# A change to a kernel

A Trainium2 kernel in raw Bass. Each change is traced through the code before it is run; then its result is given, and at the end why.

## The inputs

From the reference program:

~~~python
kernel_name = 'mk_decoder_postln_d1_seqx_r4_e05b19'
~~~

The reference program's inputs, by name, type and shape:

~~~text
x: float32 [16, 256, 256]
ctx_1024: float32 [16, 256, 256]
L0_attn_w_attn: float32 [256, 288]
L0_attn_w_proj: float32 [256, 256]
L0_xattn_Wq: float32 [256, 256]
L0_xattn_Wkv: float32 [256, 512]
L0_xattn_Wproj: float32 [256, 256]
L0_xattn_q_gamma: float32 [16]
L0_xattn_k_gamma: float32 [16]
L0_ffn_weights: float32 [256, 256]
L0_ffn_scale: float32 [256]
L0_ffn_bias: float32 [256]
~~~

## The kernel

This version passes the check below. Parts that the changes do not touch are left out, as marked.

~~~python
import concourse.bass as bass
import concourse.mybir as mybir
from contextlib import ExitStack
F32 = mybir.dt.float32
BF16 = mybir.dt.bfloat16
ALU = mybir.AluOpType
ACT = mybir.ActivationFunctionType
AX = mybir.AxisListType
P = 128
B, T, D = 16, 256, 256
H = 16
HD = D // H
TT = T // P
DC = D // P
HC = H // DC
PARTS = 3
Q_SLOTS = (0, 1, 0, 1, 0, 2)
K_SLOTS = (0, 0, 1, 1, 2, 0)
QK_ROWS = len(Q_SLOTS) * HD
ROWS = QK_ROWS + 2
SCALE = HD ** -0.5
LN_EPS = 1e-5
RMS_EPS = 1e-6
CLIP = 100.0
MASKED = -1e30
NBANK = 3
BANKED = {"wT", "xT", "qS", "kS", "vS", "maxS", "mS", "t1S", "t2S", "t3S", "cT", "kv", "kX", "x1T", "q", "qX",
          "maxX", "mX", "t1X", "t2X", "t3X", "x2T", "ffn"}
def spread(main, extra, after):
    out, n, gaps = list(main[:after]), 0, len(main) - after
    for j, step in enumerate(main[after:]):
        out.append(step)
        upto = (j + 1) * len(extra) // gaps
        out += extra[n:upto]
        n = upto
    return out
def attention(tag, chunks, lag):
    out, half = [], chunks // 2
    for n in range(chunks + 2):
        if n < chunks:
            out.append(("qk" + tag, n, lag))
        if n >= 2:
            out.append(("pv" + tag, n - 2, lag))
            if (n - 2) % half == half - 1:
                out.append(("ot" + tag, (n - 2) // half, lag))
    return out
SELF_CHUNKS, CROSS_CHUNKS = 6, 8
MAX_S, MAX_X = 12, 16
def schedule():
    part_a = spread(attention("S", SELF_CHUNKS, 0),
                    [("x2T", 0, 2)] + [("maxX", u, 1) for u in range(8)] + [("ffn", 0, 2)]
                    + [("maxX", u, 1) for u in range(8, MAX_X)] + [("ln3", 0, 2), ("mX", 0, 1)], 2)
    part_b = [("t1S", 0, 0), ("t1S", 1, 0), ("xT", 0, -1), ("t2S", 0, 0), ("qS", 0, -1), ("kS", 0, -1),
              ("t3S", 0, 0), ("vS", 0, -1), ("cT", 0, 0), ("ln1", 0, 0), ("kv", 0, 0), ("qS2", 0, -1), ("kv", 1, 0),
              ("kn", 0, 0)]
    part_c = spread(attention("X", CROSS_CHUNKS, 1),
                    [("x1T", 0, 0), ("q", 0, 0), ("qn", 0, 0)] + [("maxS", u, -1) for u in range(MAX_S)]
                    + [("mS", 0, -1)], 4)
    part_d = [("t1X", 0, 1), ("t1X", 1, 1), ("kX", 0, 0), ("t2X", 0, 1), ("qX", 0, 0), ("t3X", 0, 1),
              ("kX2", 0, 0), ("qX2", 0, 0), ("ln2", 0, 1), ("keep", 0, 0)]
    loads = [("load_res", 0, 0), ("load_x", 0, -1), ("load_ctx", 0, 0)]
    return loads + part_a + part_b + part_c + part_d
SCHEDULE = schedule()
LOOP_FROM, LOOP_TO = 3, B - 1
def active(i, lag):
    return 0 <= i - lag < B
def bank_uses():
    uses, n = {}, 0
    uses[(-1, "wT", 0)] = n
    n += 1
    for i in range(-1, B + 2):
        for step, k, lag in SCHEDULE:
            if step in BANKED and active(i, lag):
                uses[(i, step, k)] = n
                n += 1
    return uses
BANK_USES = bank_uses()
USES = sum(step in BANKED for step, _, _ in SCHEDULE)
assert USES % NBANK == 0
def plus(i, per, c):
    if isinstance(i, int):
        return i * per + c
    e = i if per == 1 else i * per
    return e + c if c > 0 else e - (-c) if c < 0 else e
def bank_at(i, step, k, back=0):
    if isinstance(i, int):
        n = BANK_USES.get((i - back, step, k))
        return (0, None) if n is None else (n % NBANK, n // NBANK)
    n = BANK_USES[(LOOP_FROM, step, k)]
    return n % NBANK, plus(i, USES // NBANK, n // NBANK - (LOOP_FROM + back) * (USES // NBANK))
SIGNALS = {
# ... lines 92 to 108 left out
def decoder_program(nc, x, ctx_in_d, w_attn, w_proj, wq, wkv, wproj, q_gamma, k_gamma, ffn_w, ffn_scale, ffn_bias,
                    out, spill):
    es = ExitStack()
    with es:
        def sb(name, shape, dt=F32):
            return es.enter_context(nc.sbuf_tensor(name, shape, dt))
        def pb(name, shape):
            return es.enter_context(nc.psum_tensor(name, shape, F32))
        def sem(name):
            return es.enter_context(nc.semaphore(name))
# ... lines 119 to 152 left out
        xT = sb("xT", [P, DC, T])
        ctxT = sb("ctxT", [P, DC, T])
        x1T = sb("x1T", [P, DC, T])
        x2T = sb("x2T", [P, DC, T])
        restS = sb("restS", [P, DC, T])
        partS = sb("partS", [P, DC, PARTS, T], BF16)
        restK = sb("restK", [HD, T])
        partK = sb("partK", [HD, PARTS, T], BF16)
        kvraw = sb("kvraw", [P, TT, 2 * D])
        qraw = sb("qraw", [P, TT, D])
# ... lines 163 to 169 left out
        partX = {n: sb(n + "_parts", [P, DC, PARTS, T], BF16) for n in "kq"}
        qaS = sb("qaS", [ROWS, H, T], BF16)
        kaS = sb("kaS", [ROWS, T], BF16)
        qaX = sb("qaX", [ROWS, H, T], BF16)
        kaX = sb("kaX", [ROWS, H, T], BF16)
        maxS = sb("maxS", [P, TT, H])
        maxX = sb("maxX", [P, TT, H])
# ... lines 177 to 183 left out
        ot = {n: sb("ot" + n, [P, 4, T]) for n in "SX"}
        rden = {n: sb("rden" + n, [P, TT, H]) for n in "SX"}
        on = {n: sb("on" + n, [P, TT, D]) for n in "SX"}
        onT = {n: sb("onT" + n, [P, DC, T]) for n in "SX"}
# ... lines 188 to 192 left out
        signal = {name: sem(name) for name in SIGNALS}
# ... lines 194 to 198 left out
        passed_sp = sem("passed_sp")
        passed_pool = sem("passed_pool")
        def some(i, lag):
            return not isinstance(i, int) or i >= lag
        def count(i, lag, name, k=None):
            per = SIGNALS[name]
            if isinstance(i, int) and i - lag >= B:
                return B * per
            return plus(i, per, (per if k is None else k) - lag * per)
        class Use:
            def __init__(self, bank, before):
                self.bank, self.n = work[bank], before
                self.filled, self.drained = filled[bank], drained[bank]
                self.used = not isinstance(before, int) or before > 0
            def __getitem__(self, at):
                return self.bank[at]
        def use(i, step, k, back=0):
            bank, before = bank_at(i, step, k, back)
            return None if before is None else Use(bank, before)
        def run(eng, steps):
            def iteration(i):
                for step, k, lag in SCHEDULE:
                    if step in steps and (not isinstance(i, int) or active(i, lag)):
                        steps[step](i, k, lag)
            for i in range(-1, LOOP_FROM):
                iteration(i)
            with eng.Fori(LOOP_FROM, LOOP_TO) as i:
                iteration(i)
            for i in range(LOOP_TO, B + 2):
                iteration(i)
# ... lines 229 to 231 left out
        def _(sp):
            def rows(i, lag):
                return bass.ds(plus(i, T, -lag * T), T) if not isinstance(i, int) else slice((i - lag) * T, (i - lag + 1) * T)
            def tokens(ap, i, lag):
                return ap[rows(i, lag), :].rearrange("(t p) d -> p t d", p=P)
            def load(i, lag, dst, src, name):
                sp.dma_start(dst[:, :, :], tokens(src, i, lag)).then_inc(signal[name], 16)
            sp.dma_start(x_in[:, :, :], tokens(x, 0, 0)).then_inc(signal["x_in"], 16)
            for dst, src in ((wa, w_attn), (wqx, wq), (wkvx, wkv), (wp, w_proj), (wpx, wproj), (wf_raw, ffn_w)):
                sp.dma_start(dst[:, :, :], src.rearrange("(c p) n -> p c n", p=P)).then_inc(weights_in, 16)
            for dst, src in ((qg, q_gamma), (kg, k_gamma)):
                for h in range(HC):
                    sp.dma_start(dst[h * HD:(h + 1) * HD, :], src.rearrange("(d a) -> d a", a=1)).then_inc(weights_in, 16)
            for dst, src in ((fscale, ffn_scale), (fbias, ffn_bias)):
                sp.dma_start(dst[:, :], src.partition_broadcast(P)).then_inc(weights_in, 16)
            def load_x(i, k, lag):
                if not (isinstance(i, int) and i - lag == 0):
                    last = use(i, "xT", 0, back=1)
                    if last:
                        sp.wait_ge(last.filled, last.n + 1)
                        sp.sem_inc(passed_sp, 1)
                    load(i, lag, x_in, x, "x_in")
            def load_ctx(i, k, lag):
                last = use(i, "cT", 0, back=1)
                if last:
                    sp.wait_ge(last.filled, last.n + 1)
                    sp.sem_inc(passed_sp, 1)
                load(i, lag, ctx, ctx_in_d, "ctx_in")
            def load_res(i, k, lag):
                source = use(i, "t3S", 0, back=1)
                if source:
                    sp.wait_ge(source.drained, source.n + 1)
                    sp.sem_inc(passed_sp, 1)
                load(i, lag, x_res, x, "x_res")
            def restack(i, lag, parts, tag, slots, dst):
                sp.wait_ge(signal[tag + "_low"], count(i, lag, tag + "_low"))
                sp.sem_inc(passed_sp, 1)
                if some(i, lag + 1):
                    sp.wait_ge(signal[tag + "_stacked"], count(i, lag + 1, tag + "_stacked"))
                    sp.sem_inc(passed_sp, 1)
                sp.dma_start(spill[tag].rearrange("(c p) m -> p c m", p=P),
                             parts[:, :, :, :].rearrange("p c a t -> p c (a t)")).then_inc(signal[tag + "_spilled"], 16)
                sp.wait_ge(signal[tag + "_spilled"], count(i, lag, tag + "_spilled"))
                sp.sem_inc(passed_sp, 1)
                src = spill[tag].rearrange("(h d) (a t) -> d h a t", d=HD, a=PARTS)
                for s, part in enumerate(slots):
                    sp.dma_start(dst[s * HD:(s + 1) * HD, :, :], src[:, :, part, :]).then_inc(signal[tag + "_stacked"], 16)
            def qS2(i, k, lag):
                sp.wait_ge(signal["kS_low"], count(i, lag, "kS_low"))
                sp.sem_inc(passed_sp, 1)
                if some(i, lag + 1):
                    sp.wait_ge(signal["scoresS"], count(i, lag + 1, "scoresS"))
                    sp.sem_inc(passed_sp, 1)
                for s, part in enumerate(K_SLOTS):
                    sp.dma_start(kaS[s * HD:(s + 1) * HD, :], partK[:, part, :]).then_inc(signal["kS_stacked"], 16)
                restack(i, lag, partS, "qS", Q_SLOTS, qaS)
            def kX2(i, k, lag):
                if some(i, lag + 1):
                    sp.wait_ge(signal["scoresX"], count(i, lag + 1, "scoresX"))
                    sp.sem_inc(passed_sp, 1)
                restack(i, lag, partX["k"], "kX", K_SLOTS, kaX)
            def qX2(i, k, lag):
                restack(i, lag, partX["q"], "qX", Q_SLOTS, qaX)
            def max_rows(i, lag, tag, neg, dst):
                source = use(i, "m" + tag, 0)
                sp.wait_ge(source.drained, source.n + 1)
                sp.sem_inc(passed_sp, 1)
                for part in range(2):
                    sp.dma_start(dst[QK_ROWS + part:QK_ROWS + part + 1, :, :], neg[:, part, :])\
                        .then_inc(signal[f"max{tag}_stacked"], 16)
            def mS(i, k, lag):
                if some(i, lag + 1):
                    sp.wait_ge(signal["scoresS"], count(i, lag + 1, "scoresS"))
                    sp.sem_inc(passed_sp, 1)
                max_rows(i, lag, "S", negS, qaS)
            def mX(i, k, lag):
                if some(i, lag + 1):
                    sp.wait_ge(signal["scoresX"], count(i, lag + 1, "scoresX"))
                    sp.sem_inc(passed_sp, 1)
                max_rows(i, lag, "X", negX, qaX)
            def ln3(i, k, lag):
                sp.wait_ge(signal["x3"], count(i, lag, "x3"))
                sp.sem_inc(passed_sp, 1)
                sp.dma_start(tokens(out, i, lag), x3[:, :, :]).then_inc(signal["stored"], 16)
            run(sp, {"load_x": load_x, "load_ctx": load_ctx, "load_res": load_res, "qS2": qS2, "kX2": kX2, "qX2": qX2,
                     "mS": mS, "mX": mX, "ln3": ln3})
            sp.wait_ge(signal["stored"], 16 * B)
        @block.tensor
        def _(pe):
            def transpose_tokens(i, step, src):
                w = use(i, step, 0)
                if w.used:
                    pe.wait_ge(w.drained, w.n)
                for c in range(DC):
                    for t in range(TT):
                        mm = pe.transpose(w[:, c * T + t * P:c * T + (t + 1) * P], src[:, t, c * P:(c + 1) * P], ident[:, :])
                mm.then_inc(w.filled, 1)
            def project_tokens(i, step, k, srcT, weights, tile_at):
                w = use(i, step, k)
                if w.used:
                    pe.wait_ge(w.drained, w.n)
                n = weights.shape[2]
                for t, col in tile_at.items():
                    for c in range(DC):
                        mm = pe.matmul(w[:, col:col + n], srcT[:, c, t * P:(t + 1) * P], weights[:, c, :],
                                       start=(c == 0), stop=(c == DC - 1))
                mm.then_inc(w.filled, 1)
            def xT_(i, k, lag):
                pe.wait_ge(signal["x_in"], count(i, lag, "x_in"))
                transpose_tokens(i, "xT", x_in)
            def qS(i, k, lag):
                source = use(i, "xT", 0)
                pe.wait_ge(source.drained, source.n + 1)
# ... lines 345 to 351 left out
                mm.then_inc(w.filled, 1)
            def kS(i, k, lag):
                w = use(i, "kS", 0)
                if w.used:
                    pe.wait_ge(w.drained, w.n)
                for c in range(DC):
                    mm = pe.matmul(w[0:HD, 0:T], wa[:, c, D:D + HD], xT[:, c, :], start=(c == 0), stop=(c == DC - 1))
                mm.then_inc(w.filled, 1)
            def vS(i, k, lag):
                project_tokens(i, "vS", 0, xT, wa[:, :, D + HD:D + 2 * HD], {0: 0, 1: HD})
            def maxS_(i, u, lag):
                if u == 0:
                    pe.wait_ge(signal["qS_stacked"], count(i, lag, "qS_stacked"))
# ... lines 365 to 393 left out
            def turn_max(i, step, last, src):
                source = use(i, *last)
                pe.wait_ge(source.drained, source.n + 1)
                w = use(i, step, 0)
                if w.used:
                    pe.wait_ge(w.drained, w.n)
                for t in range(TT):
                    mm = pe.matmul(w[0:H, t * P:(t + 1) * P], src[:, t, :], ident[:, :], start=True, stop=True)
                mm.then_inc(w.filled, 1)
            def score_slot(i, lag, tag, other, other_lag, n):
                if n >= 2:
                    pe.wait_ge(signal["exp" + tag], count(i, lag, "exp" + tag, n - 1))
                else:
                    if some(i, other_lag):
                        pe.wait_ge(signal["exp" + other], count(i, other_lag, "exp" + other))
                return score[n % 2]
# ... lines 410 to 472 left out
            def t1(tag):
                def step(i, t, lag):
                    pe.wait_ge(signal["ot" + tag], count(i, lag, "ot" + tag))
                    w = use(i, "t1" + tag, t)
                    if w.used:
                        pe.wait_ge(w.drained, w.n)
                    for g in range(4):
                        mm = pe.transpose(w[:, g * P:(g + 1) * P], ot[tag][:, g, t * P:(t + 1) * P], ident[:, :])
                    mm.then_inc(w.filled, 1)
                return step
            def t2(tag):
                def step(i, k, lag):
                    source = use(i, "t1" + tag, 1)
                    pe.wait_ge(source.drained, source.n + 1)
                    transpose_tokens(i, "t2" + tag, on[tag])
                return step
            def t3(tag, weights):
                def step(i, k, lag):
                    source = use(i, "t2" + tag, 0)
                    pe.wait_ge(source.drained, source.n + 1)
                    project_tokens(i, "t3" + tag, 0, onT[tag], weights, {0: 0, 1: D})
                return step
            def cT(i, k, lag):
                pe.wait_ge(signal["ctx_in"], count(i, lag, "ctx_in"))
                transpose_tokens(i, "cT", ctx)
            def kv(i, t, lag):
                source = use(i, "cT", 0)
                pe.wait_ge(source.drained, source.n + 1)
                project_tokens(i, "kv", t, ctxT, wkvx, {t: 0})
            def kX(i, k, lag):
                pe.wait_ge(signal["k_norm"], count(i, lag, "k_norm"))
                transpose_tokens(i, "kX", normed["k"])
            def x1T_(i, k, lag):
                pe.wait_ge(signal["x1"], count(i, lag, "x1"))
                transpose_tokens(i, "x1T", x1)
            def q_(i, k, lag):
                source = use(i, "x1T", 0)
                pe.wait_ge(source.drained, source.n + 1)
                project_tokens(i, "q", 0, x1T, wqx, {0: 0, 1: D})
            def qX(i, k, lag):
                pe.wait_ge(signal["q_norm"], count(i, lag, "q_norm"))
                transpose_tokens(i, "qX", normed["q"])
            def x2T_(i, k, lag):
                pe.wait_ge(signal["x2"], count(i, lag, "x2"))
                transpose_tokens(i, "x2T", x2)
            def ffn(i, k, lag):
                source = use(i, "x2T", 0)
                pe.wait_ge(source.drained, source.n + 1)
                project_tokens(i, "ffn", 0, x2T, wfT, {0: 0, 1: D})
# ... lines 522 to 528 left out
                                      ident[:, :])
            mm.then_inc(filled[0], 1)
            run(pe, {"xT": xT_, "qS": qS, "kS": kS, "vS": vS, "maxS": maxS_, "maxX": maxX_,
                     "mS": lambda i, k, lag: turn_max(i, "mS", ("maxS", MAX_S - 1), maxS),
                     "mX": lambda i, k, lag: turn_max(i, "mX", ("maxX", MAX_X - 1), maxX),
                     "qkS": qkS, "qkX": qkX, "pvS": pvS, "pvX": pvX, "t1S": t1("S"), "t1X": t1("X"),
                     "t2S": t2("S"), "t2X": t2("X"), "t3S": t3("S", wp), "t3X": t3("X", wpx), "cT": cT, "kv": kv,
                     "kX": kX, "x1T": x1T_, "q": q_, "qX": qX, "x2T": x2T_, "ffn": ffn})
        @block.scalar
        def _(act):
            def flat(tile):
                return tile[:, :, :].rearrange("p c t -> p (c t)")
            def turned(step, dst, reader, reader_k=0):
                def emit(i, k, lag):
                    last = use(i, reader, reader_k, back=1)
                    if last:
                        act.wait_ge(last.filled, last.n + 1)
                    w = use(i, step, 0)
                    act.wait_ge(w.filled, w.n + 1)
                    act.activation(flat(dst), w[:, :], ACT.Copy).then_inc(w.drained, 1)
                return emit
            def kv(i, t, lag):
                if some(i, lag + 1):
                    act.wait_ge(signal["k_norm"], count(i, lag + 1, "k_norm"))
                    act.wait_ge(signal["v_placed"], count(i, lag + 1, "v_placed"))
                w = use(i, "kv", t)
                act.wait_ge(w.filled, w.n + 1)
                act.activation(kvraw[:, t, :], w[:, :], ACT.Copy).then_inc(w.drained, 1)
            def q_(i, k, lag):
                if some(i, lag + 1):
                    act.wait_ge(signal["q_norm"], count(i, lag + 1, "q_norm"))
                w = use(i, "q", 0)
                act.wait_ge(w.filled, w.n + 1)
                act.activation(flat(qraw), w[:, :], ACT.Copy).then_inc(w.drained, 1)
            def qS(i, k, lag):
                w = use(i, "qS", 0)
                act.wait_ge(w.filled, w.n + 1)
                if some(i, lag + 1):
                    act.wait_ge(signal["qS_spilled"], count(i, lag + 1, "qS_spilled"))
                act.activation(partS[:, :, 0, :], w[:, :].rearrange("p (c t) -> p c t", c=DC), ACT.Copy)\
                    .then_inc(signal["qS_high"], 1)
            def kS(i, k, lag):
                w = use(i, "kS", 0)
                act.wait_ge(w.filled, w.n + 1)
                if some(i, lag + 1):
                    act.wait_ge(signal["kS_stacked"], count(i, lag + 1, "kS_stacked"))
                act.activation(partK[:, 0, :], w[0:HD, 0:T], ACT.Copy).then_inc(signal["kS_high"], 1)
            def vS(i, k, lag):
                if some(i, lag + 1):
                    act.wait_ge(signal["pvS"], count(i, lag + 1, "pvS"))
                w = use(i, "vS", 0)
                act.wait_ge(w.filled, w.n + 1)
                act.wait_ge(ones_set, 5)
                act.activation(vaS[:, :, 0:HD], w[:, 0:TT * HD].rearrange("p (t d) -> p t d", t=TT), ACT.Copy)\
                    .then_inc(w.drained, 1)
                source = use(i, "qS", 0)
                act.wait_ge(source.drained, source.n + 1)
                act.activation(partS[:, :, 1, :], restS[:, :, :], ACT.Copy).then_inc(signal["qS_mid"], 1)
                source = use(i, "kS", 0)
                act.wait_ge(source.drained, source.n + 1)
                act.activation(partK[:, 1, :], restK[:, :], ACT.Copy).then_inc(signal["kS_mid"], 1)
            def neg_high(tag, neg):
                def emit(i, k, lag):
                    w = use(i, "m" + tag, 0)
                    act.wait_ge(w.filled, w.n + 1)
                    if some(i, lag + 1):
                        act.wait_ge(signal[f"max{tag}_stacked"], count(i, lag + 1, f"max{tag}_stacked"))
                    act.activation(neg[:, 0, :], w[0:H, 0:T], ACT.Copy, scale=-1.0)\
                        .then_inc(signal[f"max{tag}_high"], 1)
                return emit
            def expS(i, n, lag):
                act.wait_ge(signal["scoresS"], count(i, lag, "scoresS", n + 1))
                if some(i, lag + 1):
                    act.wait_ge(signal["pvS"], count(i, lag + 1, "pvS", n // 3 + 1))
                if n % 3 < 2:
                    g = 2 * (n // 3) + n % 3
# ... lines 605 to 609 left out
            def expX(i, n, lag):
                act.wait_ge(signal["scoresX"], count(i, lag, "scoresX", n + 1))
                if some(i, lag + 1):
                    act.wait_ge(signal["pvX"], count(i, lag + 1, "pvX", n // 4 + 1))
                g, kt = n // 2, n % 2
                act.activation(ptX[:, kt, 4 * g:4 * g + 4, :].rearrange("p h q -> p (h q)"), score[n % 2][:, :],
                               ACT.Exp, scale=SCALE).then_inc(signal["expX"], 1)
            def otev(tag):
                def emit(i, half, lag):
                    act.wait_ge(signal["pv" + tag], count(i, lag, "pv" + tag, half + 1))
                    last = use(i, "t1" + tag, 1, back=1)
                    if last:
                        act.wait_ge(last.filled, last.n + 1)
                    act.activation(ot[tag][:, 2 * half:2 * half + 2, :].rearrange("p g t -> p (g t)"), out_bank[:, :],
                                   ACT.Copy).then_inc(signal["ot" + tag], 1)
                return emit
            def square(n, src, step, last_k):
                def emit(i, k, lag):
                    source = use(i, step, last_k)
                    act.wait_ge(source.drained, source.n + 1)
                    if some(i, lag + 1):
                        act.wait_ge(signal[n + "_ss"], count(i, lag + 1, n + "_ss"))
                    act.activation(squares[n][:, :, :], src, ACT.Square).then_inc(signal[n + "_sq"], 1)
                return emit
            def parts(n, gamma):
                def emit(i, k, lag):
                    w = use(i, n + "X", 0)
                    act.wait_ge(w.filled, w.n + 1)
                    if some(i, lag + 1):
                        act.wait_ge(signal[n + "X_low"], count(i, lag + 1, n + "X_low"))
                    act.activation(full[n][:, :, :].rearrange("p c t -> p (c t)"), w[:, :], ACT.Copy,
                                   scale=gamma[:, 0:1]).then_inc(w.drained, 1)
                    source = use(i, n + "X", 0)
                    act.wait_ge(source.drained, source.n + 1)
                    if some(i, lag + 1):
                        act.wait_ge(signal[n + "X_spilled"], count(i, lag + 1, n + "X_spilled"))
                    act.activation(partX[n][:, :, 0, :], full[n][:, :, :], ACT.Copy).then_inc(signal[n + "X_high"], 1)
                return emit
            def mid(n):
                def emit(i, k, lag):
                    act.wait_ge(signal[n + "X_rest"], count(i, lag, n + "X_rest"))
                    act.activation(partX[n][:, :, 1, :], restX[n][:, :, :], ACT.Copy).then_inc(signal[n + "X_mid"], 1)
                return emit
            act.wait_ge(weights_in, n_weights)
            act.wait_ge(filled[0], 1)
            act.activation(wfT[:, :, :].rearrange("p c o -> p (c o)"), work[0][:, :], ACT.Copy).then_inc(drained[0], 1)
            run(act, {
                "xT": turned("xT", xT, "vS"), "qS": qS, "kS": kS, "vS": vS,
                "cT": turned("cT", ctxT, "kv", 1), "kv": kv, "kn": square("k", kvraw[:, :, 0:D], "kv", 1),
                "kX": parts("k", kg), "kX2": mid("k"), "qX": parts("q", qg), "qX2": mid("q"),
                "x1T": turned("x1T", x1T, "q"), "q": q_, "qn": square("q", qraw[:, :, :], "q", 0),
                "x2T": turned("x2T", x2T, "ffn"),
                "t2S": turned("t2S", onT["S"], "t3S"), "t2X": turned("t2X", onT["X"], "t3X"),
                "mS": neg_high("S", negS), "mX": neg_high("X", negX),
                "qkS": expS, "qkX": expX, "otS": otev("S"), "otX": otev("X"),
            })
        @block.vector
        def _(dve):
            dve.memset(halfpow[:, :], -0.5).then_inc(ones_set, 1)
            dve.memset(kaS[QK_ROWS:ROWS, :], 1.0).then_inc(ones_set, 1)
            dve.memset(kaX[QK_ROWS:ROWS, :, :].rearrange("p h t -> p (h t)"), 1.0).then_inc(ones_set, 1)
            dve.memset(vaS[:, :, :], 1.0).then_inc(ones_set, 1)
            dve.memset(vaX[:, :, :, :].rearrange("p t h d -> p (t h d)"), 1.0).then_inc(ones_set, 1)
            dve.wait_ge(weights_in, n_weights)
            dve.tensor_scalar(wf_ge[:, :, :], wf_raw[:, :, :], 0.0, 2.0, ALU.is_ge, ALU.mult).then_inc(sign_set, 1)
            dve.wait_ge(sign_set, 1)
            dve.tensor_scalar(wf_sign[:, :, :], wf_ge[:, :, :], -1.0, None, ALU.add).then_inc(sign_set, 1)
            def qS(i, k, lag):
                w = use(i, "qS", 0)
                dve.wait_ge(w.filled, w.n + 1)
                dve.wait_ge(signal["qS_high"], count(i, lag, "qS_high"))
                if some(i, lag + 1):
                    dve.wait_ge(signal["qS_low"], count(i, lag + 1, "qS_low"))
                dve.tensor_tensor(restS[:, :, :], w[:, :].rearrange("p (c t) -> p c t", c=DC), partS[:, :, 0, :],
                                  ALU.subtract).then_inc(w.drained, 1)
            def kS(i, k, lag):
                w = use(i, "kS", 0)
                dve.wait_ge(w.filled, w.n + 1)
                dve.wait_ge(signal["kS_high"], count(i, lag, "kS_high"))
                if some(i, lag + 1):
                    dve.wait_ge(signal["kS_low"], count(i, lag + 1, "kS_low"))
                dve.tensor_tensor(restK[:, :], w[0:HD, 0:T], partK[:, 0, :], ALU.subtract).then_inc(w.drained, 1)
            def vS(i, k, lag):
                dve.wait_ge(signal["qS_mid"], count(i, lag, "qS_mid"))
                dve.tensor_tensor(partS[:, :, 2, :], restS[:, :, :], partS[:, :, 1, :], ALU.subtract)\
                    .then_inc(signal["qS_low"], 1)
                dve.wait_ge(signal["kS_mid"], count(i, lag, "kS_mid"))
                dve.tensor_tensor(partK[:, 2, :], restK[:, :], partK[:, 1, :], ALU.subtract)\
                    .then_inc(signal["kS_low"], 1)
            def maxS_(i, u, lag):
                if u == 0:
                    last = use(i, "mS", 0, back=1)
                    if last:
                        dve.wait_ge(last.filled, last.n + 1)
                w = use(i, "maxS", u)
                dve.wait_ge(w.filled, w.n + 1)
# ... lines 706 to 708 left out
                else:
                    dve.tensor_reduce(maxS[:, 0, 4 * (u - 8):4 * (u - 8) + 4], w[:, :].rearrange("p (h k) -> p h k", h=4),
                                      AX.X, ALU.max).then_inc(w.drained, 1)
            def maxX_(i, u, lag):
                if u == 0:
                    last = use(i, "mX", 0, back=1)
                    if last:
                        dve.wait_ge(last.filled, last.n + 1)
                w = use(i, "maxX", u)
                dve.wait_ge(w.filled, w.n + 1)
# ... lines 719 to 721 left out
            def neg_low(tag, neg):
                def emit(i, k, lag):
                    w = use(i, "m" + tag, 0)
                    dve.wait_ge(w.filled, w.n + 1)
                    dve.wait_ge(signal[f"max{tag}_high"], count(i, lag, f"max{tag}_high"))
                    if some(i, lag + 1):
                        dve.wait_ge(signal[f"max{tag}_stacked"], count(i, lag + 1, f"max{tag}_stacked"))
                    dve.scalar_tensor_tensor(neg[:, 1, :], w[0:H, 0:T], -1.0, neg[:, 0, :], ALU.mult, ALU.subtract)\
                        .then_inc(w.drained, 1)
                return emit
            def normalise(tag):
                def emit(i, t, lag):
                    w = use(i, "t1" + tag, t)
                    dve.wait_ge(w.filled, w.n + 1)
                    last = use(i, "t2" + tag, 0, back=1)
                    if last:
                        dve.wait_ge(last.filled, last.n + 1)
                    o = w[:, :].rearrange("p (h e) -> p h e", e=2 * HD)
                    dve.reciprocal(rden[tag][:, t, :], o[:, :, HD]).then_inc(signal["rden" + tag], 1)
                    dve.wait_ge(signal["rden" + tag], count(i, lag, "rden" + tag, t + 1))
                    dve.tensor_tensor(on[tag][:, t, :].rearrange("p (h d) -> p h d", d=HD), o[:, :, 0:HD],
                                      rden[tag][:, t, :].unsqueeze(2).to_broadcast([P, H, HD]), ALU.mult)\
                        .then_inc(w.drained, 1)
                return emit
            def moments(i, lag, n, src):
                for t in range(TT):
                    dve.bn_stats(stats[n][:, t, :], src[:, t, :]).then_inc(signal[f"ln{n}_stats"], 1)
                for t in range(TT):
                    dve.wait_ge(signal[f"ln{n}_stats"], count(i, lag, f"ln{n}_stats", t + 1))
                    dve.sem_inc(passed_dve, 1)
                    dve.bn_aggr(mv[n][:, t, :], stats[n][:, t, :]).then_inc(signal[f"ln{n}_aggr"], 1)
            def residual(tag, n, total, res, res_ready):
                def emit(i, k, lag):
                    w = use(i, "t3" + tag, 0)
                    dve.wait_ge(w.filled, w.n + 1)
                    dve.wait_ge(signal[res_ready], count(i, lag, res_ready))
                    if some(i, lag + 1):
                        dve.wait_ge(signal[f"x{n}"], count(i, lag + 1, f"x{n}"))
                    dve.tensor_tensor(total[:, :, :].rearrange("p t d -> p (t d)"), w[:, :],
                                      res[:, :, :].rearrange("p t d -> p (t d)"), ALU.add).then_inc(w.drained, 1)
                    dve.wait_ge(w.drained, w.n + 1)
                    moments(i, lag, n, total)
                return emit
            def apply_norm(i, lag, n, src, dst):
                dve.wait_ge(signal[f"ln{n}_rstd"], count(i, lag, f"ln{n}_rstd"))
                for t in range(TT):
                    dve.tensor_scalar(dst[:, t, :], src[:, t, :], mv[n][:, t, 0:1], rstd[n][:, t:t + 1],
                                      ALU.subtract, ALU.mult).then_inc(signal[f"x{n}"], 1)
            def ln1(i, k, lag):
                if some(i, lag + 1):
                    dve.wait_ge(signal["x1_kept"], count(i, lag + 1, "x1_kept"))
                last = use(i, "x1T", 0, back=1)
                if last:
                    dve.wait_ge(last.filled, last.n + 1)
                apply_norm(i, lag, 1, sum1, x1)
            def ln2(i, k, lag):
                if some(i, lag + 1):
                    dve.wait_ge(signal["f_sum"], count(i, lag + 1, "f_sum"))
                apply_norm(i, lag, 2, sum2, x2)
            def ln3(i, k, lag):
                if some(i, lag + 1):
                    dve.wait_ge(signal["stored"], count(i, lag + 1, "stored"))
                apply_norm(i, lag, 3, sum3, x3)
            def sum_squares(n):
                def emit(i, k, lag):
                    dve.wait_ge(signal[n + "_sq"], count(i, lag, n + "_sq"))
                    if some(i, lag + 1):
                        dve.wait_ge(signal[n + "_ms"], count(i, lag + 1, n + "_ms"))
                    dve.tensor_reduce(ss[n][:, :], squares[n][:, :, :].rearrange("p t (h d) -> p (t h) d", d=HD), AX.X,
                                      ALU.add).then_inc(signal[n + "_ss"], 1)
                return emit
            def rms(n, src, step):
                def emit(i, k, lag):
                    dve.wait_ge(signal[n + "_rs"], count(i, lag, n + "_rs"))
                    last = use(i, step, 0, back=1)
                    if last:
                        dve.wait_ge(last.filled, last.n + 1)
                    dve.tensor_tensor(normed[n][:, :, :].rearrange("p t (h d) -> p t h d", d=HD),
                                      src.rearrange("p t (h d) -> p t h d", d=HD),
                                      rs[n][:, :].rearrange("p (t h) -> p t h", t=TT).unsqueeze(3)
                                      .to_broadcast([P, TT, H, HD]), ALU.mult).then_inc(signal[n + "_norm"], 1)
                return emit
            def rest(n):
                def emit(i, k, lag):
                    dve.wait_ge(signal[n + "X_high"], count(i, lag, n + "X_high"))
                    dve.tensor_tensor(restX[n][:, :, :], full[n][:, :, :], partX[n][:, :, 0, :], ALU.subtract)\
                        .then_inc(signal[n + "X_rest"], 1)
                return emit
            def low(n):
                def emit(i, k, lag):
                    dve.wait_ge(signal[n + "X_mid"], count(i, lag, n + "X_mid"))
                    dve.tensor_tensor(partX[n][:, :, 2, :], restX[n][:, :, :], partX[n][:, :, 1, :], ALU.subtract)\
                        .then_inc(signal[n + "X_low"], 1)
                return emit
            def ffn(i, k, lag):
                w = use(i, "ffn", 0)
                dve.wait_ge(w.filled, w.n + 1)
# ... lines 819 to 821 left out
                                  fscale[:, :].unsqueeze(1).to_broadcast([P, TT, D]), ALU.mult).then_inc(w.drained, 1)
                source = use(i, "ffn", 0)
                dve.wait_ge(source.drained, source.n + 1)
                dve.tensor_tensor(f2[:, :, :], f1[:, :, :], fbias[:, :].unsqueeze(1).to_broadcast([P, TT, D]),
                                  ALU.add).then_inc(signal["f_bias"], 1)
                dve.wait_ge(signal["f_bias"], count(i, lag, "f_bias"))
                dve.tensor_scalar(f3[:, :, :], f2[:, :, :], -CLIP, CLIP, ALU.max, ALU.min).then_inc(signal["f_clip"], 1)
                dve.wait_ge(signal["f_clip"], count(i, lag, "f_clip"))
                dve.tensor_tensor(sum3[:, :, :], f3[:, :, :], x2[:, :, :], ALU.add).then_inc(signal["f_sum"], 1)
                dve.wait_ge(signal["f_sum"], count(i, lag, "f_sum"))
                moments(i, lag, 3, sum3)
            run(dve, {
                "qS": qS, "kS": kS, "vS": vS, "maxS": maxS_, "maxX": maxX_,
                "mS": neg_low("S", negS), "mX": neg_low("X", negX), "t1S": normalise("S"), "t1X": normalise("X"),
                "t3S": residual("S", 1, sum1, x_res, "x_res"), "t3X": residual("X", 2, sum2, x1_res, "x1_kept"),
                "ln1": ln1, "ln2": ln2, "ln3": ln3,
                "kn": sum_squares("k"), "qn": sum_squares("q"),
                "kX": lambda i, k, lag: (rms("k", kvraw[:, :, 0:D], "kX")(i, k, lag), rest("k")(i, k, lag)),
                "qX": lambda i, k, lag: (rms("q", qraw[:, :, :], "qX")(i, k, lag), rest("q")(i, k, lag)),
                "kX2": low("k"), "qX2": low("q"), "ffn": ffn,
            })
        @block.gpsimd
        def _(pool):
            def gate():
                pool.sem_inc(passed_pool, 1)
# ... lines 847 to 867 left out
            def inverse_root(i, lag, n):
                pool.wait_ge(signal[n + "_ss"], count(i, lag, n + "_ss"))
                if some(i, lag + 1):
                    pool.wait_ge(signal[n + "_rs"], count(i, lag + 1, n + "_rs"))
                gate()
                pool.tensor_scalar(ms[n][:, :], ss[n][:, :], 1.0 / HD, RMS_EPS, ALU.mult, ALU.add)\
                    .then_inc(signal[n + "_ms"], 1)
                if some(i, lag + 1):
                    pool.wait_ge(signal[n + "_norm"], count(i, lag + 1, n + "_norm"))
                pool.wait_ge(signal[n + "_ms"], count(i, lag, n + "_ms"))
                pool.tensor_tensor(rs[n][:, :], ms[n][:, :], halfpow[:, :], ALU.pow).then_inc(signal[n + "_rs"], 1)
            def kn(i, k, lag):
                inverse_root(i, lag, "k")
            def place_v(i, k, lag):
                if some(i, lag + 1):
                    pool.wait_ge(signal["pvX"], count(i, lag + 1, "pvX"))
                source = use(i, "kv", 1)
                pool.wait_ge(source.drained, source.n + 1)
                for t in range(TT):
                    gate()
                    pool.tensor_copy(vaX[:, t, :, 0:HD], kvraw[:, t, D:2 * D].rearrange("p (h d) -> p h d", d=HD))\
                        .then_inc(signal["v_placed"], 1)
            def rstd_of(n):
                def emit(i, lag):
                    pool.wait_ge(signal[f"ln{n}_aggr"], count(i, lag, f"ln{n}_aggr"))
                    if some(i, lag + 1):
                        pool.wait_ge(signal[f"ln{n}_rstd"], count(i, lag + 1, f"ln{n}_rstd"))
                    gate()
                    pool.tensor_scalar(ve[n][:, :], mv[n][:, :, 1], LN_EPS, None, ALU.add)\
                        .then_inc(signal[f"ln{n}_var"], 1)
                    if some(i, lag + 1):
                        pool.wait_ge(signal["x%d" % n], count(i, lag + 1, "x%d" % n))
                    pool.wait_ge(signal[f"ln{n}_var"], count(i, lag, f"ln{n}_var"))
                    pool.tensor_tensor(rstd[n][:, :], ve[n][:, :], halfpow[:, 0:TT], ALU.pow)\
                        .then_inc(signal[f"ln{n}_rstd"], 1)
                return emit
            def keep_x1(i, lag):
                pool.wait_ge(signal["x1"], count(i, lag, "x1"))
                source = use(i, "t3X", 0)
                if source:
                    pool.wait_ge(source.drained, source.n + 1)
                gate()
                pool.tensor_copy(x1_res[:, :, :], x1[:, :, :]).then_inc(signal["x1_kept"], 1)
            run(pool, {
                "qkS": mask, "t3S": lambda i, k, lag: rstd_of(1)(i, lag), "kn": kn,
                "qn": lambda i, k, lag: inverse_root(i, lag, "q"),
                "kX2": place_v,
                "t3X": lambda i, k, lag: rstd_of(2)(i, lag),
                "ffn": lambda i, k, lag: rstd_of(3)(i, lag),
                "keep": lambda i, k, lag: keep_x1(i, lag),
            })
_IN = ["x", "ctx_1024", "L0_attn_w_attn", "L0_attn_w_proj", "L0_xattn_Wq", "L0_xattn_Wkv", "L0_xattn_Wproj",
       "L0_xattn_q_gamma", "L0_xattn_k_gamma", "L0_ffn_weights", "L0_ffn_scale", "L0_ffn_bias"]
def build(nc):
    shapes = {"x": [B * T, D], "ctx_1024": [B * T, D], "L0_attn_w_attn": [D, D + 2 * HD], "L0_attn_w_proj": [D, D],
              "L0_xattn_Wq": [D, D], "L0_xattn_Wkv": [D, 2 * D], "L0_xattn_Wproj": [D, D], "L0_xattn_q_gamma": [HD],
              "L0_xattn_k_gamma": [HD], "L0_ffn_weights": [D, D], "L0_ffn_scale": [D], "L0_ffn_bias": [D]}
    ins = [nc.dram_tensor("in_" + n, shapes[n], F32, kind="ExternalInput").ap() for n in _IN]
    out = nc.dram_tensor("out", [B * T, D], F32, kind="ExternalOutput").ap()
    spill = {tag: nc.dram_tensor("spill_" + tag, [D, PARTS * T], BF16, kind="Internal").ap()
             for tag in ("qS", "kX", "qX")}
    decoder_program(nc, *ins, out, spill)
# ... lines 930 to 942 left out
~~~

## The check

Each version is built for the chip and then run in the instruction-level simulator with its race detector on. The run must end, and the outputs must be finite and agree with the reference within bounds. A version can fail by a data race, a semaphore race, a deadlock, NaN or inf, wrong values, a read of memory that it has not written, or a refusal by the build. The simulator fills memory that was never written with NaN and refuses most reads of bytes that still belong to an earlier tile.

## Change 1, to the kernel above

~~~diff
--- before.py
+++ after.py
@@ -24,42 +24,33 @@
 CLIP = 100.0
 MASKED = -1e30
 NBANK = 3
+SELF_CHUNKS, CROSS_CHUNKS = 6, 8
+MAX_S, MAX_X = 12, 16
+LAG = {
+    "load_x": -1, "xT": -1, "qS": -1, "kS": -1, "vS": -1, "qS2": -1, "qS3": -1, "maxS": -1, "mS": -1,
+    "load_res": 0, "qkS": 0, "pvS": 0, "otS": 0, "t1S": 0, "t2S": 0, "t3S": 0, "ln1": 0,
+    "load_ctx": 0, "cT": 0, "kv": 0, "kn": 0, "kX": 0, "kX2": 0, "kX3": 0, "vX": 0,
+    "x1T": 0, "q": 0, "qn": 0, "qX": 0, "qX2": 0, "qX3": 0,
+    "keep": 1, "maxX": 1, "mX": 1, "qkX": 1, "pvX": 1, "otX": 1,
+    "t1X": 2, "t2X": 2, "t3X": 2, "ln2": 2, "x2T": 2, "ffn": 2, "ln3": 2,
+}
 BANKED = {"wT", "xT", "qS", "kS", "vS", "maxS", "mS", "t1S", "t2S", "t3S", "cT", "kv", "kX", "x1T", "q", "qX",
           "maxX", "mX", "t1X", "t2X", "t3X", "x2T", "ffn"}
-def spread(main, extra, after):
-    out, n, gaps = list(main[:after]), 0, len(main) - after
-    for j, step in enumerate(main[after:]):
-        out.append(step)
-        upto = (j + 1) * len(extra) // gaps
-        out += extra[n:upto]
-        n = upto
+ORDER = """
+load_res load_x load_ctx
+qkS:0 qkS:1 t1X:0 t1X:1 qkS:2 xT pvS:0 t2X cT qkS:3 pvS:1 qS kS t3X vS qkS:4 qS2 pvS:2 otS:0 kv:0 ln2 maxX:0 maxX:1
+kv:1 qkS:5 x2T maxX:2 maxX:3 pvS:3 maxX:4 maxX:5 kn qS3 ffn maxX:6 maxX:7 pvS:4 maxX:8 maxX:9 pvS:5 maxX:10
+maxX:11 otS:1 maxX:12 maxX:13 ln3 maxX:14 maxX:15 kX kX2 mX
+t1S:0 t1S:1 qkX:0 qkX:1 t2S qkX:2 pvX:0 t3S keep maxS:0 maxS:1 maxS:2 ln1 qkX:3 pvX:1 maxS:3 maxS:4 x1T qkX:4 pvX:2
+maxS:5 q qn qkX:5 pvX:3 otX:0 maxS:6 maxS:7 qkX:6 pvX:4 maxS:8 maxS:9 qkX:7 pvX:5 qX qX2 kX3 qX3 maxS:10 maxS:11
+pvX:6 mS pvX:7 otX:1 vX
+"""
+def schedule():
+    out = []
+    for item in ORDER.split():
+        step, _, k = item.partition(":")
+        out.append((step, int(k or 0), LAG[step]))
     return out
-def attention(tag, chunks, lag):
-    out, half = [], chunks // 2
-    for n in range(chunks + 2):
-        if n < chunks:
-            out.append(("qk" + tag, n, lag))
-        if n >= 2:
-            out.append(("pv" + tag, n - 2, lag))
-            if (n - 2) % half == half - 1:
-                out.append(("ot" + tag, (n - 2) // half, lag))
-    return out
-SELF_CHUNKS, CROSS_CHUNKS = 6, 8
-MAX_S, MAX_X = 12, 16
-def schedule():
-    part_a = spread(attention("S", SELF_CHUNKS, 0),
-                    [("x2T", 0, 2)] + [("maxX", u, 1) for u in range(8)] + [("ffn", 0, 2)]
-                    + [("maxX", u, 1) for u in range(8, MAX_X)] + [("ln3", 0, 2), ("mX", 0, 1)], 2)
-    part_b = [("t1S", 0, 0), ("t1S", 1, 0), ("xT", 0, -1), ("t2S", 0, 0), ("qS", 0, -1), ("kS", 0, -1),
-              ("t3S", 0, 0), ("vS", 0, -1), ("cT", 0, 0), ("ln1", 0, 0), ("kv", 0, 0), ("qS2", 0, -1), ("kv", 1, 0),
-              ("kn", 0, 0)]
-    part_c = spread(attention("X", CROSS_CHUNKS, 1),
-                    [("x1T", 0, 0), ("q", 0, 0), ("qn", 0, 0)] + [("maxS", u, -1) for u in range(MAX_S)]
-                    + [("mS", 0, -1)], 4)
-    part_d = [("t1X", 0, 1), ("t1X", 1, 1), ("kX", 0, 0), ("t2X", 0, 1), ("qX", 0, 0), ("t3X", 0, 1),
-              ("kX2", 0, 0), ("qX2", 0, 0), ("ln2", 0, 1), ("keep", 0, 0)]
-    loads = [("load_res", 0, 0), ("load_x", 0, -1), ("load_ctx", 0, 0)]
-    return loads + part_a + part_b + part_c + part_d
 SCHEDULE = schedule()
 LOOP_FROM, LOOP_TO = 3, B - 1
 def active(i, lag):
@@ -263,20 +254,30 @@
                     sp.wait_ge(source.drained, source.n + 1)
                     sp.sem_inc(passed_sp, 1)
                 load(i, lag, x_res, x, "x_res")
-            def restack(i, lag, parts, tag, slots, dst):
-                sp.wait_ge(signal[tag + "_low"], count(i, lag, tag + "_low"))
-                sp.sem_inc(passed_sp, 1)
-                if some(i, lag + 1):
-                    sp.wait_ge(signal[tag + "_stacked"], count(i, lag + 1, tag + "_stacked"))
+            def spilling(tag, parts):
+                def emit(i, k, lag):
+                    sp.wait_ge(signal[tag + "_low"], count(i, lag, tag + "_low"))
                     sp.sem_inc(passed_sp, 1)
-                sp.dma_start(spill[tag].rearrange("(c p) m -> p c m", p=P),
-                             parts[:, :, :, :].rearrange("p c a t -> p c (a t)")).then_inc(signal[tag + "_spilled"], 16)
-                sp.wait_ge(signal[tag + "_spilled"], count(i, lag, tag + "_spilled"))
-                sp.sem_inc(passed_sp, 1)
-                src = spill[tag].rearrange("(h d) (a t) -> d h a t", d=HD, a=PARTS)
-                for s, part in enumerate(slots):
-                    sp.dma_start(dst[s * HD:(s + 1) * HD, :, :], src[:, :, part, :]).then_inc(signal[tag + "_stacked"], 16)
-            def qS2(i, k, lag):
+                    if some(i, lag + 1):
+                        sp.wait_ge(signal[tag + "_stacked"], count(i, lag + 1, tag + "_stacked"))
+                        sp.sem_inc(passed_sp, 1)
+                    sp.dma_start(spill[tag].rearrange("(c p) m -> p c m", p=P),
+                                 parts[:, :, :, :].rearrange("p c a t -> p c (a t)"))\
+                        .then_inc(signal[tag + "_spilled"], 16)
+                return emit
+            def stacking(tag, slots, dst, scores):
+                def emit(i, k, lag):
+                    if some(i, lag + 1):
+                        sp.wait_ge(signal[scores], count(i, lag + 1, scores))
+                        sp.sem_inc(passed_sp, 1)
+                    sp.wait_ge(signal[tag + "_spilled"], count(i, lag, tag + "_spilled"))
+                    sp.sem_inc(passed_sp, 1)
+                    src = spill[tag].rearrange("(h d) (a t) -> d h a t", d=HD, a=PARTS)
+                    for s, part in enumerate(slots):
+                        sp.dma_start(dst[s * HD:(s + 1) * HD, :, :], src[:, :, part, :])\
+                            .then_inc(signal[tag + "_stacked"], 16)
+                return emit
+            def qS3(i, k, lag):
                 sp.wait_ge(signal["kS_low"], count(i, lag, "kS_low"))
                 sp.sem_inc(passed_sp, 1)
                 if some(i, lag + 1):
@@ -284,14 +285,7 @@
                     sp.sem_inc(passed_sp, 1)
                 for s, part in enumerate(K_SLOTS):
                     sp.dma_start(kaS[s * HD:(s + 1) * HD, :], partK[:, part, :]).then_inc(signal["kS_stacked"], 16)
-                restack(i, lag, partS, "qS", Q_SLOTS, qaS)
-            def kX2(i, k, lag):
-                if some(i, lag + 1):
-                    sp.wait_ge(signal["scoresX"], count(i, lag + 1, "scoresX"))
-                    sp.sem_inc(passed_sp, 1)
-                restack(i, lag, partX["k"], "kX", K_SLOTS, kaX)
-            def qX2(i, k, lag):
-                restack(i, lag, partX["q"], "qX", Q_SLOTS, qaX)
+                stacking("qS", Q_SLOTS, qaS, "scoresS")(i, k, lag)
             def max_rows(i, lag, tag, neg, dst):
                 source = use(i, "m" + tag, 0)
                 sp.wait_ge(source.drained, source.n + 1)
@@ -313,8 +307,9 @@
                 sp.wait_ge(signal["x3"], count(i, lag, "x3"))
                 sp.sem_inc(passed_sp, 1)
                 sp.dma_start(tokens(out, i, lag), x3[:, :, :]).then_inc(signal["stored"], 16)
-            run(sp, {"load_x": load_x, "load_ctx": load_ctx, "load_res": load_res, "qS2": qS2, "kX2": kX2, "qX2": qX2,
-                     "mS": mS, "mX": mX, "ln3": ln3})
+            run(sp, {"load_x": load_x, "load_ctx": load_ctx, "load_res": load_res, "qS2": spilling("qS", partS),
+                     "qS3": qS3, "kX2": spilling("kX", partX["k"]), "kX3": stacking("kX", K_SLOTS, kaX, "scoresX"),
+                     "qX2": spilling("qX", partX["q"]), "qX3": stacking("qX", Q_SLOTS, qaX, "scoresX"), "mS": mS, "mX": mX, "ln3": ln3})
             sp.wait_ge(signal["stored"], 16 * B)
         @block.tensor
         def _(pe):
@@ -538,9 +533,9 @@
         def _(act):
             def flat(tile):
                 return tile[:, :, :].rearrange("p c t -> p (c t)")
-            def turned(step, dst, reader, reader_k=0):
-                def emit(i, k, lag):
-                    last = use(i, reader, reader_k, back=1)
+            def copy_out(step, dst, product, product_k=0):
+                def emit(i, k, lag):
+                    last = use(i, product, product_k, back=1)
                     if last:
                         act.wait_ge(last.filled, last.n + 1)
                     w = use(i, step, 0)
@@ -654,12 +649,12 @@
             act.wait_ge(filled[0], 1)
             act.activation(wfT[:, :, :].rearrange("p c o -> p (c o)"), work[0][:, :], ACT.Copy).then_inc(drained[0], 1)
             run(act, {
-                "xT": turned("xT", xT, "vS"), "qS": qS, "kS": kS, "vS": vS,
-                "cT": turned("cT", ctxT, "kv", 1), "kv": kv, "kn": square("k", kvraw[:, :, 0:D], "kv", 1),
+                "xT": copy_out("xT", xT, "vS"), "qS": qS, "kS": kS, "vS": vS,
+                "cT": copy_out("cT", ctxT, "kv", 1), "kv": kv, "kn": square("k", kvraw[:, :, 0:D], "kv", 1),
                 "kX": parts("k", kg), "kX2": mid("k"), "qX": parts("q", qg), "qX2": mid("q"),
-                "x1T": turned("x1T", x1T, "q"), "q": q_, "qn": square("q", qraw[:, :, :], "q", 0),
-                "x2T": turned("x2T", x2T, "ffn"),
-                "t2S": turned("t2S", onT["S"], "t3S"), "t2X": turned("t2X", onT["X"], "t3X"),
+                "x1T": copy_out("x1T", x1T, "q"), "q": q_, "qn": square("q", qraw[:, :, :], "q", 0),
+                "x2T": copy_out("x2T", x2T, "ffn"),
+                "t2S": copy_out("t2S", onT["S"], "t3S"), "t2X": copy_out("t2X", onT["X"], "t3X"),
                 "mS": neg_high("S", negS), "mX": neg_high("X", negX),
                 "qkS": expS, "qkX": expX, "otS": otev("S"), "otX": otev("X"),
             })
@@ -911,7 +906,7 @@
             run(pool, {
                 "qkS": mask, "t3S": lambda i, k, lag: rstd_of(1)(i, lag), "kn": kn,
                 "qn": lambda i, k, lag: inverse_root(i, lag, "q"),
-                "kX2": place_v,
+                "vX": place_v,
                 "t3X": lambda i, k, lag: rstd_of(2)(i, lag),
                 "ffn": lambda i, k, lag: rstd_of(3)(i, lag),
                 "keep": lambda i, k, lag: keep_x1(i, lag),
~~~

### Trace

**1. The diff, hunk by hunk.**
- Schedule hunk: `spread`, `attention` and the four parts give way to `ORDER` and `LAG`. t1X, t2X, t3X and ln2 move from lag 1 to 2, and keep from 0 to 1. New steps are qS3, kX3, qX3 and vX. xT, qS, kS, vS, cT and kv move in among the qkS/pvS chunks. Work banks, `filled`/`drained` counts and every engine's issue order change.
- SP hunks: `restack` splits into `spilling` (DRAM `spill`, `_spilled`) and `stacking` (qaS, kaX, qaX, `_stacked`). The `scoresX` wait of `kX2` moves into `stacking`.
- SP `run`: the new steps are registered.
- ACT hunks: `turned` is renamed `copy_out` and its call sites follow.
- Pool hunk: `place_v` moves from kX2 to vX.

**2. Is the bank arithmetic still whole?** Banked steps in `ORDER`: xT, cT, qS, kS, vS, x2T, ffn, kX, mX, x1T, q, qX and mS give 13; t1X 2, t2X, t3X, t1S 2, t2S and t3S give 8; kv 2, maxX 16, maxS 12. The sum is 51, so USES % 3 is 0. The largest lag is 2, so iteration 2 is full and `back=1` at LOOP_FROM = 3 is regular. i = 14 with lag -1 reaches batch 15, and i = 17 with lag 2 also reaches batch 15. `assert USES % NBANK == 0` closes this.

**3. Does keep at lag 1 keep the right batch?** At i, `count(i, 1, "x1")` asks for batch i-1. `use(i, "t3X", 0)` is now batch i-2, the previous reader of `x1_res`. keep precedes ln1 in `ORDER`, and ln1 of batch i waits for `count(i, lag + 1, "x1_kept")`, which is batch i-1. At i = 1, t3X is inactive, `use` returns None and `if source` skips it. Consistent.

**4. Does the split of `restack` lose an order?** `spilling` keeps the `_low` and old `_stacked` waits before writing `spill`. `stacking` waits for `_spilled` before reading it. kX3 waits for `scoresX` through batch i-1 before writing kaX, and qX3 does so for qaX. On SP, qX2 comes before kX3, and qX2 waits only for `qX_low`; kX3 follows qkX:7 in the schedule. qS3 still waits for `kS_low` and `scoresS`. The full DMA increments are waited for, which is the completion order the Trainium skill's DMA page requires.

**5. Do the attention chunks keep their mutual order?** qkS/pvS/otS run 0, 1, 2, pv0, 3, pv1, 4, pv2, ot0, 5, pv3, pv4, pv5, ot1, as `attention` produced. All of S still precedes all of X in an iteration, with lags 0 and 1, so `score_slot`'s cross waits keep their meaning.

**6. What do the lag -1 steps wait for now that they sit inside the S chunks?** ACT vS begins:
`if some(i, lag + 1): act.wait_ge(signal["pvS"], count(i, lag + 1, "pvS"))`.
With lag = -1 this is `count(i, 0, "pvS")` = (i + 1) · per, meaning all of pvS of batch i. At i = -1, `some(-1, 0)` is false, so nothing is waited for. At i = 0 the value is one whole batch.

Formerly vS stood in part_b, after the whole of part_a, so ACT had already issued expS 0 to 5. Now the order is `qkS:3 pvS:1 qS kS t3X vS qkS:4 qS2 pvS:2 otS:0 kv:0 ... kv:1 qkS:5 ... pvS:3`. ACT handles qkS:n as `expS`, so at vS it has issued expS 0 to 3 only. The Trainium skill's PSUM page calls the ScalarE queue strict FIFO, so expS:4 and expS:5 stay behind the vS wait.

**7. Can PE finish pvS of batch i without those?** `otev` asks for `half + 1` of pvS at otS:0 and otS:1, so the second count belongs to the chunks before otS:1, namely pvS:3 to pvS:5. At i = 0, qkS:4 needs three exps and qkS:5 needs four (`count(..., n - 1)`), so both can issue. pvS:4 and pvS:5 consume the probabilities of expS:4 and expS:5, which ACT has not issued. The exact wait lines of pvS and the body of expS are left out, so this point is tested on a later trip using printed lines only.

**8. The same wait at i = 1.** maxX is active (lag 1). The banked run is vS = n, kv:0 = n+1, maxX:0 = n+2, maxX:1 = n+3, kv:1 = n+4. With three banks, kv:1 reuses kv:0's bank. PE kv:1 goes through `project_tokens`: `if w.used: pe.wait_ge(w.drained, w.n)`, so it needs kv:0's drain. That drain is ACT's `kvraw` copy, `.then_inc(w.drained, 1)`, issued after vS on ACT.

PE therefore cannot pass kv:1, and pvS:3, pvS:4 and pvS:5 follow kv:1 on PE. ACT waits at vS for those pvS increments while PE waits at kv:1 for ACT. The cycle closes on printed lines alone, so even if i = 0 were somehow survived, i = 1 is not. No other engine raises `pvS` in the printed code, and kv's drained count comes only from ACT.

**9. Remaining places, briefly.** ACT qS and kS wait for `qS_spilled` and `kS_stacked` through batch i. SP issued those in the previous iteration (qS2/qS3 at i-1), so they do not stall. `place_v` at vX waits for pvX through batch i-1 and for kv:1's drain; vX follows pvX:7 in `ORDER`, and the next readers of vaX come at the next iteration. ACT `copy_out` is only a rename, with every call site changed.

**10. Weighing.** The bank numbering, the keep lag and the split spill/stack hold. The vS evacuation was moved ahead of expS:4 and expS:5 while its wait for the whole of pvS of the same batch stayed. ACT blocks on that wait at i = 0, where pvS:4 and pvS:5 lack their input, and the cycle through kv:1 at i = 1 is certain on any timing. No race or wrong value is found that would be met earlier. The forecast is a deadlock between ScalarE and TensorE.

Verdict before the run: it deadlocks (chance of passing: 3 in 100).

### Result

The version deadlocked.

~~~text
DeadlockException: Deadlock detected!
simulate(): machine quiescent with 50 timeline(s) still parked — deadlock:
  core 0 I-106: parked on SemWait { wait: SyncWait { sync_type: semaphore, id: 111, ant_name: Some("qS_low"), wait_mode: sem_ge_imm, wait_value: Some(2), wait_reg: None }, receive_overhead_ns: 0 }
  core 0 I-2545: parked on SemWait { wait: SyncWait { sync_type: semaphore, id: 129, ant_name: Some("pvS"), wait_mode: sem_ge_imm, wait_value: Some(2), wait_reg: None }, receive_overhead_ns: 4 }
  core 0 I-3248: parked on SemWait { wait: SyncWait { sync_type: semaphore, id: 110, ant_name: Some("qS_mid"), wait_mode: sem_ge_imm, wait_value: Some(2), wait_reg: None }, receive_overhead_ns: 7 }
  core 0 I-4167: parked on SemWait { wait: SyncWait { sync_type: semaphore, id: 127, ant_name: Some("expS"), wait_mode: sem_ge_imm, wait_value: Some(5), wait_reg: None }, receive_overhead_ns: 8 }
[cut]
~~~

## Trying a fix

Steps 6 and 7 found it: I-2545 is ScalarE's `vS` wait for `pvS` 2, I-4167 TensorE's for `expS` 5; `qS_low` and `qS_mid` at 2 are stuck behind. A repair must evacuate V after `otS:1`; this one keeps the middle and low parts early.

~~~diff
--- before.py
+++ after.py
@@ -39,7 +39,7 @@
 ORDER = """
 load_res load_x load_ctx
-qkS:0 qkS:1 t1X:0 t1X:1 qkS:2 xT pvS:0 t2X cT qkS:3 pvS:1 qS kS t3X vS qkS:4 qS2 pvS:2 otS:0 kv:0 ln2 maxX:0 maxX:1
+qkS:0 qkS:1 t1X:0 t1X:1 qkS:2 xT pvS:0 t2X cT qkS:3 pvS:1 qS kS t3X qkS:4 qS2 pvS:2 otS:0 kv:0 ln2 maxX:0 maxX:1
 kv:1 qkS:5 x2T maxX:2 maxX:3 pvS:3 maxX:4 maxX:5 kn qS3 ffn maxX:6 maxX:7 pvS:4 maxX:8 maxX:9 pvS:5 maxX:10
-maxX:11 otS:1 maxX:12 maxX:13 ln3 maxX:14 maxX:15 kX kX2 mX
+maxX:11 otS:1 vS maxX:12 maxX:13 ln3 maxX:14 maxX:15 kX kX2 mX
 t1S:0 t1S:1 qkX:0 qkX:1 t2S qkX:2 pvX:0 t3S keep maxS:0 maxS:1 maxS:2 ln1 qkX:3 pvX:1 maxS:3 maxS:4 x1T qkX:4 pvX:2
 maxS:5 q qn qkX:5 pvX:3 otX:0 maxS:6 maxS:7 qkX:6 pvX:4 maxS:8 maxS:9 qkX:7 pvX:5 qX qX2 kX3 qX3 maxS:10 maxS:11
@@ -577,4 +577,5 @@
                 act.activation(vaS[:, :, 0:HD], w[:, 0:TT * HD].rearrange("p (t d) -> p t d", t=TT), ACT.Copy)\
                     .then_inc(w.drained, 1)
+            def mids(i, k, lag):
                 source = use(i, "qS", 0)
                 act.wait_ge(source.drained, source.n + 1)
@@ -650,5 +651,5 @@
             act.activation(wfT[:, :, :].rearrange("p c o -> p (c o)"), work[0][:, :], ACT.Copy).then_inc(drained[0], 1)
             run(act, {
-                "xT": copy_out("xT", xT, "vS"), "qS": qS, "kS": kS, "vS": vS,
+                "xT": copy_out("xT", xT, "vS"), "qS": qS, "kS": kS, "qS2": mids, "vS": vS,
                 "cT": copy_out("cT", ctxT, "kv", 1), "kv": kv, "kn": square("k", kvraw[:, :, 0:D], "kv", 1),
                 "kX": parts("k", kg), "kX2": mid("k"), "qX": parts("q", qg), "qX2": mid("q"),
@@ -685,5 +686,5 @@
                     dve.wait_ge(signal["kS_low"], count(i, lag + 1, "kS_low"))
                 dve.tensor_tensor(restK[:, :], w[0:HD, 0:T], partK[:, 0, :], ALU.subtract).then_inc(w.drained, 1)
-            def vS(i, k, lag):
+            def lows(i, k, lag):
                 dve.wait_ge(signal["qS_mid"], count(i, lag, "qS_mid"))
                 dve.tensor_tensor(partS[:, :, 2, :], restS[:, :, :], partS[:, :, 1, :], ALU.subtract)\
@@ -827,5 +828,5 @@
                 moments(i, lag, 3, sum3)
             run(dve, {
-                "qS": qS, "kS": kS, "vS": vS, "maxS": maxS_, "maxX": maxX_,
+                "qS": qS, "kS": kS, "qS2": lows, "maxS": maxS_, "maxX": maxX_,
                 "mS": neg_low("S", negS), "mX": neg_low("X", negX), "t1S": normalise("S"), "t1X": normalise("X"),
                 "t3S": residual("S", 1, sum1, x_res, "x_res"), "t3X": residual("X", 2, sum2, x1_res, "x1_kept"),
~~~

After `otS:1` ScalarE has issued every `expS` and already waited for the same `pvS` count, so the `vS` wait adds no cycle. The middle parts need only the drains of `qS` and `kS`, and the low parts only the middle ones; the split keeps these waits, and the 51 bank uses are unchanged. The risk is a second fault, such as `otX` overwriting `ot` that the lag 2 `t1X` reads; TensorE order before `pvX` should cover that. A pass is likely. Chance of passing: 82 in 100.

The patched version passed the check.

The run confirms that the cycle is gone and that the split and renumbered banks pass together; no hunk was run alone, nor the version on a chip. The patch cures the fault. It gives up the early V projection and evacuation, which now follow `otS:1`. "I-4167 TensorE's" was a guess: the message names no engine, and its number above DVE's I-3248 makes Pool's left-out `mask` likelier. That a repair "must evacuate V after `otS:1`" is too strict: by the printed waits `vS` directly before `otS:1` would also do, since `otS:1` waits for the same `pvS` count and every `expS` is issued by then (not run).

## Why change 1 failed

The rule is the code's wait against program order: a wait for at least a count can be met only by increments that need nothing issued behind it on its own in-order queue. In the first kernel the identical wait was safe because vS stood in `part_b`, after all of `part_a`. The Trainium skill's PSUM page calls ScalarE's queue strict FIFO, so a chip would hang too (not run).

The trace in hindsight. The forecast was right. Step 6 decided it, with step 7 naming pvS:4 and pvS:5 as starved; step 7 rested partly on the left-out pvS and expS lines, and the parked waits and the pass of the patched version settle that doubt at i = 0.

Step 10's "of the same batch" holds only for the batch of expS:4 and expS:5, not for that of vS: with lag -1, vS in iteration i belongs to batch i + 1, and it waits for batch i, as step 6 says. Step 4's "waits only for `qX_low`" omits the old `qX_stacked` wait that the same step lists; this slip does not change the forecast. Step 8's "on printed lines alone" says too much, since the lines that raise `pvS` are left out. Its i = 1 cycle is not run, since ACT never leaves i = 0. Its "PE waits at kv:1" is also unshown: with vS at n, maxX:1 at n+3 already takes vS's bank, though PE's wait there is left out. The counts recomputed (51 uses, 17 per bank; three and four exps) agree.

To carry over. When a software-pipelined schedule moves a step earlier on an in-order queue, check that the increments its waits ask for do not need instructions now issued behind it on that queue.
